# Adapter-conditioned layer norm, shared expert and routed two-choice expert mixture

A Trainium2 kernel in raw Bass, and a series of changes to it. Each change is traced through the code, then its result is given.

Five engine programs share one step numbering, `range(FIRST, NS)`, in which batch-row pair `p` occupies offsets from `base(p)`: adapter matmuls, layer norm, gating and row scatter run beside the shared expert's `gemm1` and `gemm2`. A second loop over `NX` tiles then runs the routed experts on gathered rows and scatter-adds the results to the output. Expert weights pass through units: sync (ScalarE for units 0 and 1) loads `stage`, ScalarE takes absolute sums and the fp16 high half, PE's `unit_bound` transposes and broadcasts the sums, VectorE derives a scale and writes the low half. Units below `EARLY` run at steps given by `START`; the others run every `PACE` chunks of the tile loop. Only counting semaphores order the engines, so a call's place in each program decides what can stand behind an unmet wait.

## The inputs

The reference program's inputs, by name, type and shape:

~~~text
x: float32 [16, 256, 256]
itok_B_0_6: int32 [16]
L0_cond_down_w: float32 [8, 256, 128]
L0_cond_down_b: float32 [8, 128]
L0_cond_up_w: float32 [8, 128, 256]
L0_cond_up_b: float32 [8, 256]
L0_cond_ln_g: float32 [8, 256]
L0_cond_ln_b: float32 [8, 256]
L0_ffn_gate_w: float32 [256, 8]
L0_ffn_gate_b: float32 [8]
L0_ffn_sh_w1: float32 [256, 1024]
L0_ffn_sh_b1: float32 [1024]
L0_ffn_sh_w2: float32 [1024, 256]
L0_ffn_sh_b2: float32 [256]
L0_ffn_ew1: float32 [8, 256, 1024]
L0_ffn_eb1: float32 [8, 1024]
L0_ffn_ew2: float32 [8, 1024, 256]
L0_ffn_eb2: float32 [8, 256]
~~~

## The kernel

This version passes the check below. Parts that the changes do not touch are left out, as marked.

~~~python
import itertools
from contextlib import ExitStack
import concourse.bass as bass
from concourse import mybir
F32 = mybir.dt.float32
F16 = mybir.dt.float16
I32 = mybir.dt.int32
U32 = mybir.dt.uint32
ALU = mybir.AluOpType
ACT = mybir.ActivationFunctionType
AX = mybir.AxisListType
B, S, D = 16, 256, 256
NE, I = 8, 1024
P = 128
NP = B // 2
TS = 256
NF = 2 * B * S // TS
NX = NF - 1 + NE
CAP = B * S + TS
ROWS = NE * CAP + TS
RH = 2 * D + 8
EXPMASK = 0x7F800000
TINY = 1e-30
NOWHERE = 1 << 20
NM = NE + 4
FIRST = -7
NS = 4 * NP
def base(p):
    return 7 * p // 2 + FIRST
def at(s, o):
    return [p for p in range(NP) if s - base(p) == o]
UNITS = [(NE, 0), (NE, 1)] + [(e, m) for e in range(NE) for m in range(2)]
NU = len(UNITS)
EARLY = 6
START = [-7, -5, 23, 25, 27, 29]
PACE = 8
def early(s, d):
    return [u for u in range(EARLY) if s == START[u] + d]
def late(n, c, d):
    return [u for u in range(EARLY, NU) if 4 * n + c - PACE * (u - EARLY) == d]
def adaln_moe(nc, x, xt, ids, wpack, vecs, gnb, gate_w, gate_b, w1, w2, b1, b2, out):
    ctx = ExitStack()
    with ctx:
        def sb(name, shape, dt):
            return ctx.enter_context(nc.sbuf_tensor(name, shape, dt))
        def sem(name):
            return ctx.enter_context(nc.semaphore(name))
        xs_d = nc.dram_tensor("xs_rows", (ROWS, RH // 2), I32, kind="Internal").ap()
        wreg = sb("wreg", [P, NE * 4096], F32)
        hf = sb("hf", [P, 4, 512], F32)
        hh = sb("hh", [P, 2, 4096], F16)
        hl = sb("hl", [P, 2, 4096], F16)
        stage = sb("stage", [P, 2, 2048], F32)
        xT16 = sb("xT16", [P, 3, 2048], F16)
        b2w = sb("b2w", [P, 2, 2, D], F32)
        b2t = sb("b2t", [P, 3, D], F32)
        b2s = sb("b2s", [P, D], F32)
        prm = sb("prm", [P, NE + 1, 16], F32)
        prme = sb("prme", [P, 3, 16], F32)
        ident = sb("ident", [P, P], F32)
        b1t = sb("b1t", [P, NE + 1, 8], F32)
        mxa = sb("mxa", [P, NM], F32)
        sm = sb("sm", [P, 20], F32)
        xgm = sb("xgm", [P, 4, 2, 4], F32)
        wsel = sb("wsel", [P, 4, 3, 2], F32)
        etab = sb("etab", [1, 4 * NX + NE], I32)
        we = wreg[:, :].bitcast(F16)
        weu = we.rearrange("p (e m h n) -> p e m h n", e=NE, m=2, h=2)
        wsh = weu[:, NE - 1, :, :, :]
        def carve(first, end, *sizes):
            ends = list(itertools.accumulate(sizes, initial=first))
            assert ends[-1] <= end, (ends[-1], end)
            return [wreg[:, a:a + n] for a, n in zip(ends, sizes)]
        SLOT = [4096 * i for i in range(NE + 1)]
        xT_, wpk_, zT_, st_, mv_, rs_, gnb_t, gw_, gwh_, gb, mxs, mxd, onesf, idt_, ones_, tri_, half = carve(
            SLOT[2], SLOT[3], 1536, 1540, 512, 24, 16, 48, 32, 16, 16, NE, NM, NM, P, B, 64, 64, 4)
        ups_, gbs_, Mp_, r_iota, base_, Lg_, MX_, EX_, ix_, MQ_, PQ_, pos_, rw_, mgs = carve(
            SLOT[3], SLOT[4], 768, 2048, 64, NE, 16, 64, 64, 64, 64, 128, 64, 24, 32, 4)
        yb_, k_iota, e_iota, j_iota, ltri_, t0_, t3_, zpad_, ge_ = carve(
            SLOT[4], 19408, 2048, NX, NE, 16, 64, 5 * NE, 2 * NX, RH, 128)
        xr_, acc_ = carve(19408, SLOT[7], 3120, 6144)
        tg_, = carve(SLOT[3] + 3500, SLOT[4], NX * NE)
        xT = xT_.rearrange("p (s n) -> p s n", s=3)
        wpk = wpk_[:, 0:1539].rearrange("p (s n) -> p s n", s=3)
        zT = zT_.rearrange("p (s n) -> p s n", s=2)
        st = st_.rearrange("p (i a) -> p i a", a=6)
        mv = mv_.rearrange("p (r i a) -> p r i a", r=2, a=2)
        rs = rs_.rearrange("p (r k i) -> p r k i", r=2, k=6)
        gw = gw_.rearrange("p (k e) -> p k e", k=2)
        gwh = gwh_.bitcast(F16).rearrange("p (k n) -> p k n", k=2)
        idt = idt_[0:1, :].bitcast(I32)
        ups = ups_.rearrange("p (s d) -> p s d", s=3)
        gbs = gbs_.rearrange("p (s q d) -> p s q d", s=4, q=2)
        yb = yb_.rearrange("p (r b n) -> p r b n", r=2, b=2)
        ones, tri = ones_.bitcast(F16), tri_.bitcast(F16)
        Mp = Mp_.bitcast(F16).rearrange("p (r k e) -> p r k e", r=2, e=NE)
        base16 = base_.bitcast(F16)[0:1, 0:32].rearrange("p (i e) -> p i e", e=NE)
        Lg, MX, EX = (a.rearrange("p (r i e) -> p r i e", r=2, e=NE) for a in (Lg_, MX_, EX_))
        ix8 = ix_.bitcast(U32).rearrange("p (r i e) -> p r i e", r=2, e=NE)
        MQ = MQ_.rearrange("p (r i q e) -> p r i q e", r=2, q=2, e=NE)
        PQ = PQ_.rearrange("p (i q e) -> p i q e", q=2, e=NE)
        pos = pos_.bitcast(I32).rearrange("p (r i q) -> p r i q", r=3, q=2)
        rw = rw_.rearrange("p (k i) -> p k i", i=4)
        xr = xr_.bitcast(F16).rearrange("p (r i n) -> p r i n", r=3, n=RH)
        acc = acc_.rearrange("p (r i d) -> p r i d", r=6, d=D)
        zpad = zpad_.bitcast(F16).rearrange("p (j n) -> p j n", j=2)
        ltri = ltri_[0:1, :].rearrange("p (a b) -> p a b", b=NE)
        t0 = t0_[0:1, :].rearrange("p (k e) -> p k e", e=NE)
        t3 = t3_[0:1, :].rearrange("p (k n) -> p k n", n=NX)
        ge = ge_[0:1, :].rearrange("p (a b) -> p a b", b=16)
        tg = tg_[0:1, :].rearrange("p (a b) -> p a b", b=NE)
        H = [ctx.enter_context(nc.psum_tensor(f"H{i}", [P, 512], F32)) for i in range(4)]
        Y = [ctx.enter_context(nc.psum_tensor(f"Y{i}", [P, 512], F32)) for i in range(2)]
        U = ctx.enter_context(nc.psum_tensor("U", [P, 512], F32))
        Z = ctx.enter_context(nc.psum_tensor("Z", [P, 512], F32))
        XS, XI, XM = sm[:, 0:1], sm[:, 1:2], sm[:, 2:3]
        HI_, TMP, WI, HB = sm[:, 3:4], sm[:, 4:5], sm[:, 5:6], sm[:, 6:7]
        XN, GM, TMP2 = sm[:, 7:8], sm[:, 8:9], sm[:, 9:10]
        small_max = sm[0:NM, 10:11]
        GS, GI, LS = sm[:, 11:12], sm[:, 14:15], sm[:, 15:16]
        M = H[3]
        LG = M[:, 0:64].rearrange("p (i n) -> p i n", i=4)
        RANK = M[:, 64:96].rearrange("p (i e) -> p i e", e=NE)
        COUNT = M[:, 96:104]
        def bound(u):
            return (M if u < 2 else U)[:, 0:P]
        def part(u):
            return sm[:, 16 + u % 2:17 + u % 2]
        def scale_of(u):
            return sm[:, 12 + u % 2:13 + u % 2]
        def unit_dst(u):
            ex, m = UNITS[u]
            return wsh[:, m, :, :] if ex == NE else weu[:, ex, m, :, :]
        def xT16_of(p):
            return xT16[:, p % 3, :].rearrange("p (a t) -> p a t", a=4)
        def xTe_of(n):
            return xT16[:, (0, 0, 2)[n % 3], (n % 3 == 1) * 1024:(n % 3 == 1) * 1024 + 1024].rearrange("p (a t) -> p a t", a=4)
# ... lines 138 to 140 left out
        def yo_of(n):
            return (hhw, hlw)[n % 2]
        def acc_of(b):
            return acc[:, b // 2 % 6, 2 * (b % 2):2 * (b % 2) + 2, :]
        def yb_of(b):
            return yb[:, b // 2 % 2, b % 2, :]
        def bc(ap, shape):
            return ap.broadcast_to(shape)
# ... lines 149 to 161 left out
        pe_h, pe_y = sem("pe_h"), sem("pe_y")
        a_z, a_n, a_xh, a_ex, a_g, a_hh, a_sum, a_high = (sem("a_" + n) for n in ("z", "n", "xh", "ex", "g", "hh", "sum", "high"))
        ae_g, ae_prm, ae_b2 = sem("ae_g"), sem("ae_prm"), sem("ae_b2")
        v_own = sem("v_own")
        v_mxs, v_mxd, v_xs, v_gate, v_const, v_zpad = (sem("v_" + n) for n in ("mxs", "mxd", "xs", "gate", "const", "zpad"))
        v_y, v_rs, v_t, v_xl, v_L, v_M, v_sc, v_pos, v_meta = (sem("v_" + n) for n in ("y", "rs", "t", "xl", "L", "M", "sc", "pos", "meta"))
        v_lo, v_acc, v_scale, v_low, v_ptab, v_etab = (sem("v_" + n) for n in ("lo", "acc", "scale", "low", "ptab", "etab"))
        ve_lo, v_yo, v_sel = (sem("v_" + n) for n in ("elo", "yo", "sel"))
        q_set, q_ident, q_tri, q_iota = (sem("q_" + n) for n in ("set", "ident", "tri", "iota"))
# ... lines 171 to 173 left out
        def scattered(eng):
            for i in range(3):
                eng.wait_ge(d_row[i], 16 * 8 * len(range(i, NP, 3)))
        def stored(eng):
            for i in range(6):
                eng.wait_ge(d_out[i], 32 * len(range(i, NP, 6)))
        def stage_source(u):
            ex, m = UNITS[u]
            dst = stage[:, u % 2, :]
            if m == 0:
                return w1[ex].rearrange("(k p) n -> p k n", p=P), dst.rearrange("p (k n) -> p k n", k=2)
            return w2[ex].rearrange("(k p) n -> p k n", p=P), dst.rearrange("p (k n) -> p k n", k=8)
        def sync_program(sp):
            def load_x(p):
                if p >= 6:
                    sp.wait_ge(d_out[p % 6], 32)
                sp.dma_start(acc[:, p % 6, :, :], x[2 * p:2 * p + 2].rearrange("b (j p) d -> p (b j) d", p=P)).then_inc(d_x[p % 6], 16)
            def load_xT(b):
                if b >= 3:
                    sp.wait_ge(p_z, b - 2)
                sp.dma_start(xT[:, b % 3, :], xt[b].rearrange("p k n -> p (k n)")).then_inc(d_xT[b % 3], 16)
            def load_adapter(b):
                if b >= 3:
                    sp.wait_ge(p_up, b - 2)
                    sp.wait_ge(q_xb, b - 2)
                r = sp.value_load(idt[0:1, b:b + 1], min_val=0, max_val=NE - 1)
                sp.dma_start(wpk[:, b % 3, :], wpack[bass.ds(r, 1), :, :].rearrange("a p n -> p (a n)")).then_inc(d_wp[b % 3], 16)
                sp.dma_start(ups[:, b % 3, :], vecs[bass.ds(r, 1), 0:D].broadcast_to([P, D])).then_inc(d_up[b % 3], 16)
            def load_gb(b):
                if b >= 4:
                    sp.wait_ge(q_xn, b - 3)
                r = sp.value_load(idt[0:1, b:b + 1], min_val=0, max_val=NE - 1)
                sp.dma_start(gbs[:, b % 4, :, :].rearrange("p q d -> p (q d)"), vecs[bass.ds(r, 1), D:3 * D].broadcast_to([P, 2 * D])).then_inc(d_gb[b % 4], 16)
            def turn_rows(p):
                sp.wait_ge(v_xl, p + 1)
                if p >= 3:
                    sp.wait_ge(p_h, 8 * (p - 2))
                    sp.wait_ge(p_lg, p - 2)
                for i in range(4):
                    sp.dma_start_transpose(xT16_of(p)[:, :, i * P:(i + 1) * P], xr[:, p % 3, i, 0:2 * D]).then_inc(d_tr[p % 3], 16)
            def load_stage(u):
                if u >= 2:
                    sp.wait_ge(v_low, u - 1)
                src, dst = stage_source(u)
                sp.dma_start(dst, src).then_inc(d_st[u % 2], 16)
            def store_out(b):
                sp.wait_ge(v_acc, b + 1)
                sp.dma_start(out[b].rearrange("(j p) d -> p j d", p=P), acc_of(b)).then_inc(d_out[b // 2 % 6], 16)
            def pad(e):
                r = sp.value_load(etab[0:1, 4 * NX + e:4 * NX + e + 1], min_val=0, max_val=ROWS - TS)
                sp.dma_start(xs_d[bass.ds(r, TS), :].rearrange("(j p) n -> p j n", p=P), zpad[:, :, :].bitcast(I32)).then_inc(d_pad, 16)
            def load_rows(n):
                if n == 0:
                    scattered(sp)
                    sp.wait_ge(d_pad, 16 * (NE + 1))
                if n < 3:
                    sp.wait_ge(p_h, 8 * (NP - 1))
                    sp.wait_ge(p_lg, NP - 1)
                else:
                    sp.wait_ge(pe_h, 4 * (n - 2))
                r = sp.value_load(etab[0:1, NX + n:NX + n + 1], min_val=0, max_val=ROWS - TS)
                sp.dma_start_transpose(xTe_of(n), xs_d[bass.ds(r, TS), 0:D].bitcast(F16)).then_inc(d_xe[n % 3], 16)
                if n >= 4:
                    sp.wait_ge(d_add, 32 * (n - 3))
                sp.dma_start(xgm[:, n % 4, :, :], xs_d[bass.ds(r, TS), D:RH // 2].bitcast(F32).rearrange("(j p) d -> p j d", p=P)).then_inc(d_me[n % 4], 16)
                if n >= 3:
                    sp.wait_ge(q_b2, 3 * (n - 2))
                e = sp.value_load(etab[0:1, n:n + 1], min_val=0, max_val=NE - 1)
                sp.dma_start(b2t[:, n % 3, :], b2[bass.ds(e, 1), :].broadcast_to([P, D])).then_inc(d_b2[n % 3], 16)
            sp.dma_start(idt[:, :], ids.rearrange("(a b) -> a b", a=1)).then_inc(d_ids, 16)
            load_xT(0)
            load_xT(1)
            load_x(0)
            sp.wait_ge(d_ids, 16)
            load_adapter(0)
            load_adapter(1)
            for dst, src in ((gnb_t[:, :], gnb.rearrange("t e (a c) -> (t e a) c", c=32)),
                             (b1t[:, :, :], b1),
                             (gw[:, :, :], gate_w.rearrange("(k p) e -> p k e", p=P)),
                             (gb[:, :], gate_b.rearrange("(a e) -> a e", a=1).broadcast_to([P, NE]))):
                sp.dma_start(dst, src, allow_slow_non_contiguous=True).then_inc(d_small, 16)
            load_gb(0)
            load_gb(1)
            load_xT(2)
            load_adapter(2)
            load_x(1)
            sp.wait_ge(v_zpad, 1)
            sp.dma_start(xs_d[NE * CAP:ROWS, :].rearrange("(j p) n -> p j n", p=P), zpad[:, :, :].bitcast(I32)).then_inc(d_pad, 16)
            sp.dma_start(b2s[:, :], b2[NE:NE + 1, :].broadcast_to([P, D])).then_inc(d_b2s, 16)
            for s in range(FIRST, NS):
                for p in at(s, 6):
                    turn_rows(p)
                for p in at(s, -2):
                    if p >= 2:
                        load_x(p)
                for p in at(s, -1):
                    if p >= 1:
                        load_xT(2 * p + 1)
                        load_gb(2 * p)
                        load_gb(2 * p + 1)
                        load_adapter(2 * p + 1)
                for p in at(s, 0):
                    if p + 1 < NP:
                        load_xT(2 * p + 2) if p else None
                for p in at(s, 2):
                    if 2 * p + 4 <= 2 * NP and p + 1 < NP and p:
                        load_adapter(2 * p + 2)
                if s >= 6 and s % 2 == 0:
                    store_out((s - 6) // 2)
                for u in range(2, EARLY):
                    if s == START[u] - 2:
                        load_stage(u)
                if s == 26:
                    sp.wait_ge(v_ptab, 1)
                    for e in range(NE):
                        pad(e)
                if s == 27:
                    sp.wait_ge(v_etab, 1)
                if s == 30:
                    for n in range(2):
                        load_rows(n)
            load_stage(EARLY)
            for b in range(B - 3, B):
                store_out(b)
            for n in range(NX + 1):
                if n + 2 < NX:
                    load_rows(n + 2)
                for c in range(4):
                    for u in late(n, c, -4):
                        load_stage(u)
            sp.wait_ge(d_add, 32 * NX)
        def gpsimd_program(pool):
            pool.memset(ident[:, :], 0.0).then_inc(q_set, 1)
            pool.memset(ones[:, :], 1.0).then_inc(q_set, 1)
            pool.memset(onesf[:, :], 1.0).then_inc(q_set, 1)
            pool.memset(half[:, :], -0.5).then_inc(q_set, 1)
            pool.wait_ge(q_set, 4)
            pool.affine_select(out=ident[:, :], in_=ident[:, :], compare_op=ALU.not_equal, fill=1.0, base=0,
                               pattern=[[-1, P]], channel_multiplier=1).then_inc(q_ident, 1)
            pool.affine_select(out=tri[:, :], in_=ones[:, :], compare_op=ALU.is_gt, fill=0.0, base=0,
                               pattern=[[1, P]], channel_multiplier=-1).then_inc(q_tri, 1)
            pool.iota(t3_[:, 0:NX].bitcast(I32), pattern=[[1, NX]], base=0, channel_multiplier=0).then_inc(q_iota, 1)
            def xb(b):
                pool.wait_ge(d_up[b % 3], 16 * (b // 3 + 1))
                pool.wait_ge(d_x[b // 2 % 6], 16 * (b // 12 + 1))
                if b >= 4:
                    pool.wait_ge(v_xl, b // 2 - 1)
                    pool.wait_ge(q_acc, b - 3)
                    pool.wait_ge(a_xh, b // 2 - 1)
                pool.tensor_tensor(yb_of(b).rearrange("p (j d) -> p j d", j=2), acc_of(b),
                                   bc(ups[:, b % 3, :].unsqueeze(1), [P, 2, D]), ALU.add).then_inc(q_xb, 1)
            def root(p):
                pool.wait_ge(v_var, p + 1)
                pool.tensor_tensor(rs[:, p % 2, 1, :], rs[:, p % 2, 0, :], half[:, :], ALU.pow).then_inc(q_root, 1)
            def rows(b):
                pool.wait_ge(v_t, b + 1)
                y = yb_of(b).rearrange("p (j d) -> p j d", j=2)
                pool.tensor_tensor(y, y, bc(gbs[:, b % 4, 1:2, :], [P, 2, D]), ALU.add).then_inc(q_xn, 1)
            def residual(b):
                pool.wait_ge(q_xn, b + 1)
                pool.tensor_tensor(acc_of(b), acc_of(b), yb_of(b).rearrange("p (j d) -> p j d", j=2), ALU.add).then_inc(q_acc, 1)
            def tokens(p):
                if p >= 3:
                    pool.wait_ge(d_row[p % 3], 16 * 8 * (p // 3))
                pool.iota(xr[:, p % 3, :, 2 * D + 6:RH].bitcast(I32), pattern=[[P, 4], [0, 1]], base=512 * p, channel_multiplier=1).then_inc(q_tok, 1)
            def scatter(p, i):
                pool.wait_ge(v_pos, p + 1)
                pool.wait_ge(v_meta, p + 1)
                pool.wait_ge(v_xl, p + 1)
                pool.wait_ge(q_tok, p + 1)
                for q in range(2):
                    pool.indirect_dma_start(xs_d, bass.IndirectOffsetOnAxis(pos[:, p % 3, i, q:q + 1], 0), xr[:, p % 3, i, :].bitcast(I32), None).then_inc(d_row[p % 3], 16)
            for s in range(FIRST, NS):
                for p in at(s, 10):
                    scatter(p, 2)
                    scatter(p, 3)
                for p in at(s, 3):
                    root(p)
                for p in at(s, 5):
                    rows(2 * p)
                    rows(2 * p + 1)
                for p in at(s, 0):
                    xb(2 * p)
                for p in at(s, 1):
                    xb(2 * p + 1)
                for p in at(s, 6):
                    residual(2 * p)
                    residual(2 * p + 1)
                    tokens(p)
                for p in at(s, 9):
                    scatter(p, 0)
                    scatter(p, 1)
# ... lines 366 to 375 left out
            def add_rows(n):
                pool.wait_ge(v_yo, n + 1)
                if n:
                    pool.wait_ge(d_add, 32 * n)
                for j in range(2):
                    pool.indirect_dma_start(out_rows, bass.IndirectOffsetOnAxis(xgm[:, n % 4, j, 3:4].bitcast(I32), 0), yo_of(n)[:, j, :],
                                            None, bounds_check=B * S - 1, oob_is_err=False, compute_op=ALU.add).then_inc(d_add, 16)
            weigh_bias(0)
# ... lines 384 to 388 left out
        def scalar_program(act):
# ... lines 390 to 392 left out
            def relu(b):
                act.wait_ge(p_z, b + 1)
                if b >= 2:
                    act.wait_ge(p_up, b - 1)
                act.activation(zT[:, b % 2, :], Z[:, 0:256], ACT.Relu, bias=wpk[:, b % 3, 512:513]).then_inc(a_z, 1)
            def norm(p):
                act.wait_ge(v_rs, p + 1)
                r = rs[:, p % 2, :, :]
                for i in range(4):
                    y = yb[:, p % 2, i // 2, i % 2 * D:(i % 2 + 1) * D]
                    act.activation(y, y, ACT.Identity, bias=r[:, 5, i:i + 1], scale=r[:, 4, i:i + 1]).then_inc(a_n, 1)
            def high_rows(p):
                act.wait_ge(q_xn, 2 * p + 2)
                act.wait_ge(v_xs, 1)
                if p >= 3:
                    act.wait_ge(d_row[p % 3], 16 * 8 * (p // 3))
                    act.wait_ge(d_tr[p % 3], 16 * 4 * (p // 3))
                act.activation(xr[:, p % 3, :, 0:D], yb[:, p % 2, :, :].rearrange("p b (j d) -> p (b j) d", j=2), ACT.Copy, scale=XS).then_inc(a_xh, 1)
            def exps(p):
                act.wait_ge(v_sc, p + 1)
                act.activation(EX[:, p % 2, :, :], EX[:, p % 2, :, :], ACT.Exp).then_inc(a_ex, 1)
            def unit_out_free(u):
                ex, m = UNITS[u]
                if m == 0 and ex == 2:
                    act.wait_ge(v_xl, NP)
                    act.wait_ge(q_acc, B)
                    act.wait_ge(p_up, B)
# ... lines 420 to 426 left out
            def unit_sums(u):
                unit_out_free(u)
                act.wait_ge(d_st[u % 2], 16 * (u // 2 + 1))
                if u >= 2:
                    act.wait_ge(p_sum, u - 1)
                act.activation(unit_dst(u)[:, 0, :], stage[:, u % 2, :], ACT.Abs, accum_out=part(u)).then_inc(a_sum, 1)
            def unit_high(u):
                act.wait_ge(a_sum, u + 1)
                act.wait_ge(v_scale, u + 1)
                act.activation(unit_dst(u)[:, 0, :], stage[:, u % 2, :], ACT.Copy, scale=scale_of(u)).then_inc(a_high, 1)
            def gelu(t, c):
                g = 8 * t + c
                pr = prm[:, NE, :]
                act.wait_ge(p_h, g + 1)
                act.wait_ge(v_scale, 2)
                if g >= 4:
                    act.wait_ge(v_lo, (g - 4) // 2 + 1)
                act.activation(hf[:, g % 4, :], H[g % 3][:, :], ACT.Gelu_apprx_tanh, bias=pr[:, c:c + 1], scale=pr[:, 8:9]).then_inc(a_g, 1)
            def high_h(t, q):
                pr = prm[:, NE, :]
                g = 8 * t + 2 * q
                act.wait_ge(a_g, g + 2)
                if t >= 2:
                    act.wait_ge(p_y, 2 * (t - 1))
                act.activation(hh[:, t % 2, q * 1024:(q + 1) * 1024], hf[:, g % 4:g % 4 + 2, :].rearrange("p a n -> p (a n)"), ACT.Copy, scale=pr[:, 9:10]).then_inc(a_hh, 1)
            for s in range(FIRST, NS):
                t, q = s // 4, s % 4
                if s >= 0:
                    gelu(t, 2 * q)
                    gelu(t, 2 * q + 1)
                    high_h(t, q)
                for p in at(s, 5):
                    high_rows(p)
                for p in at(s, 8):
                    exps(p)
                for p in at(s, 4):
                    norm(p)
                for p in at(s, 0):
                    relu(2 * p)
                for p in at(s, 1):
                    relu(2 * p + 1)
                for u in early(s, 1):
                    unit_high(u)
                for u in early(s, 0):
                    unit_sums(u)
            def gelu_tile(n, c):
# ... lines 473 to 480 left out
                if n:
                    act.wait_ge(ve_lo, 4 * (n - 1) + c + 1)
                else:
                    act.wait_ge(v_lo, 4 * NP)
                for half in range(2):
                    ch = 2 * c + half
                    act.activation(hf[:, c, half * 256:(half + 1) * 256], H[c][:, half * 256:(half + 1) * 256],
                                   ACT.Gelu_apprx_tanh, bias=pr[:, ch:ch + 1], scale=pr[:, 8:9]).then_inc(ae_g, 1)
            def first_bias(n):
                act.wait_ge(v_sel, n + 1)
                if n:
                    act.wait_ge(q_b2, 3 * n)
                else:
                    act.wait_ge(d_b2s, 16)
                for j in range(2):
                    act.activation(b2f[:, j, :], b2s[:, :], ACT.Copy, scale=wsel[:, n % 4, 2, j:j + 1]).then_inc(ae_b2, 1)
            for n in range(NX):
                for c in range(4):
                    gelu_tile(n, c)
                    if c == 1 and n:
                        first_bias(n - 1)
                    for u in late(n, c, 3):
                        unit_high(u)
                    for u in late(n, c, 0):
                        unit_sums(u)
            first_bias(NX - 1)
        def vector_program(dve):
            own = itertools.count(1)
            def pow2(src, inverse, scale, tmp=TMP):
                dve.tensor_scalar(tmp.bitcast(I32), src.bitcast(I32), EXPMASK, None, ALU.bitwise_and).then_inc(v_own, 1)
                dve.wait_ge(v_own, next(own))
                dve.tensor_scalar(inverse, tmp, TINY, 2.0 ** -14, ALU.max, ALU.mult).then_inc(v_own, 1)
                dve.wait_ge(v_own, next(own))
                return dve.reciprocal(scale, inverse)
# ... lines 515 to 548 left out
            def gate_halves():
                pow2(mxa[:, NE + 3:NE + 4], GI, GS, TMP2).then_inc(v_own, 1)
                dve.wait_ge(v_own, next(own))
                dve.tensor_scalar(LS, GI, XI, None, ALU.mult).then_inc(v_own, 1)
                next(own)
                dve.tensor_scalar(gwh[:, :, 0:NE], gw[:, :, :], GS, None, ALU.mult).then_inc(v_own, 1)
                dve.wait_ge(v_own, next(own))
                dve.scalar_tensor_tensor(gwh[:, :, NE:2 * NE], gw[:, :, :], GS, gwh[:, :, 0:NE], ALU.mult, ALU.subtract).then_inc(v_gate, 1)
# ... lines 557 to 565 left out
            def unit_scale(u):
# ... lines 567 to 573 left out
                if m == 0:
# ... lines 575 to 578 left out
                    pow2(HB, HI_, pr[:, 9:10], TMP2).then_inc(v_scale, 1)
                else:
                    dve.tensor_scalar(pr[:, 10:11], WI, HI_, None, ALU.mult).then_inc(v_scale, 1)
                dve.wait_ge(v_scale, u + 1)
            def unit_low(u):
                dve.wait_ge(a_high, u + 1)
                dve.scalar_tensor_tensor(unit_dst(u)[:, 1, :], stage[:, u % 2, :], scale_of(u), unit_dst(u)[:, 0, :],
                                         ALU.mult, ALU.subtract).then_inc(v_low, 1)
            def statistics(b):
                dve.wait_ge(p_up, b + 1)
# ... lines 589 to 600 left out
            def variances(p, n):
                dve.wait_ge(v_own, n)
                dve.tensor_scalar(rs[:, p % 2, 0, :], mv[:, p % 2, :, 1], 1e-5, None, ALU.add).then_inc(v_var, 1)
# ... lines 604 to 613 left out
            def gain(b):
                dve.wait_ge(a_n, 2 * b + 2)
                dve.wait_ge(d_gb[b % 4], 16 * (b // 4 + 1))
                y = yb_of(b).rearrange("p (j d) -> p j d", j=2)
                dve.tensor_tensor(y, y, bc(gbs[:, b % 4, 0:1, :], [P, 2, D]), ALU.mult).then_inc(v_t, 1)
            def low_rows(p):
                dve.wait_ge(a_xh, p + 1)
                dve.scalar_tensor_tensor(xr[:, p % 3, :, D:2 * D], yb[:, p % 2, :, :].rearrange("p b (j d) -> p (b j) d", j=2), XS,
                                         xr[:, p % 3, :, 0:D], ALU.mult, ALU.subtract).then_inc(v_xl, 1)
            def choose(p):
                r = p % 2
                L = Lg[:, r, :, :]
# ... lines 626 to 727 left out
            def shared_rows(b):
                pr = prm[:, NE, :]
                dve.wait_ge(p_y, b + 1)
                dve.wait_ge(q_acc, b + 1)
                a = acc_of(b).rearrange("p j d -> p (j d)")
                dve.scalar_tensor_tensor(a, Y[b % 2][:, :], pr[:, 10:11], a, ALU.mult, ALU.add).then_inc(v_acc, 1)
            for s in range(FIRST, NS):
                t, q = s // 4, s % 4
                if s >= 6 and s % 2 == 0:
                    shared_rows((s - 6) // 2)
                for p in at(s, 6):
                    low_rows(p)
                for p in at(s, 4):
                    roots(p)
                for p in at(s, 5):
                    gain(2 * p)
                    gain(2 * p + 1)
                for p in at(s, 9):
                    place(p)
                    weigh(p)
                for p in at(s, 8):
                    choose(p)
                for p in at(s, 2):
                    statistics(2 * p)
                for p in at(s, 3):
                    variances(p, statistics(2 * p + 1))
                if s == 27:
                    tables()
                if s == FIRST:
                    gate_halves()
                    constants()
                for u in early(s, 2):
                    unit_low(u)
                for u in early(s, 1):
                    unit_scale(u)
                if s >= 0:
                    low_h(t, q)
            def split_h(n, c):
                pr = prme[:, n % 3, :]
                dst = slice(c * 512, (c + 1) * 512)
                if n >= 2:
                    dve.wait_ge(pe_y, n - 1)
                else:
                    dve.wait_ge(p_y, B - 2 + 2 * n)
                dve.wait_ge(ae_g, 8 * n + 2 * c + 2)
# ... lines 773 to 776 left out
            def select(n):
                pr, w, m = prme[:, n % 3, :], wsel[:, n % 4, :, :], xgm[:, n % 4, :, :]
                dve.wait_ge(d_me[n % 4], 16 * (n // 4 + 1))
                dve.wait_ge(ae_prm, n + 1)
# ... lines 781 to 800 left out
            for n in range(NX + 1):
                if n < NX:
                    for c in range(4):
                        split_h(n, c)
                        for u in late(n, c, 4):
                            unit_low(u)
                        for u in late(n, c, 2):
                            unit_scale(u)
                        if n == 0 and c == 0:
# ... lines 810 to 816 left out
        def tensor_program(pe):
# ... lines 818 to 822 left out
            pe.matmul(U[:, 128:128 + NM], onesf[0:NM, :], mxd[0:NM, :], start=True, stop=True).then_inc(p_mxb, 1)
            def unit_bound(u):
                pe.wait_ge(a_sum, u + 1)
                if u:
                    pe.wait_ge(v_scale, u)
                if u == 2:
                    pe.wait_ge(v_y, B)
                pe.matmul(bound(u), part(u).broadcast_to([P, P]), ident[:, :], start=True, stop=True).then_inc(p_sum, 1)
            def down(b):
                pe.wait_ge(d_wp[b % 3], 16 * (b // 3 + 1))
                pe.wait_ge(d_xT[b % 3], 16 * (b // 3 + 1))
                if b:
                    pe.wait_ge(a_z, b)
                for k in range(2):
                    t = pe.matmul(Z[:, 0:256], wpk[:, b % 3, k * P:(k + 1) * P], xT[:, b % 3, k * 256:(k + 1) * 256],
                                  start=k == 0, stop=k == 1)
                t.then_inc(p_z, 1)
            def up(b):
                pe.wait_ge(a_z, b + 1)
                if b:
                    pe.wait_ge(v_y, b)
                else:
                    pe.wait_ge(v_xs, 1)
                for j in range(2):
                    t = pe.matmul(U[:, j * D:(j + 1) * D], zT[:, b % 2, j * P:(j + 1) * P], wpk[:, b % 3, 256:512], start=True, stop=True)
                t.then_inc(p_up, 1)
            def logits(p):
                pe.wait_ge(d_tr[p % 3], 16 * 4 * (p // 3 + 1))
                pe.wait_ge(v_gate, 1)
                if p:
                    pe.wait_ge(v_pos, p)
                else:
                    pe.wait_ge(v_scale, 2)
                xp = xT16_of(p)
                for i in range(4):
                    for k in range(2):
                        pe.matmul(LG[:, i, :], xp[:, k, i * P:(i + 1) * P], gwh[:, k, 0:2 * NE], start=k == 0, stop=False, skip_group_check=True)
                    for k in range(2):
                        t = pe.matmul(LG[:, i, 0:NE], xp[:, 2 + k, i * P:(i + 1) * P], gwh[:, k, 0:NE], start=False, stop=k == 1, skip_group_check=True)
                t.then_inc(p_lg, 1)
            def rank(p):
                r = p % 2
                pe.wait_ge(v_M, p + 1)
                pe.wait_ge(v_const, 1)
                pe.wait_ge(v_L, p + 1)
                if p == 0:
                    pe.wait_ge(q_tri, 1)
                pe.matmul(RANK, ones[0:1, :], base16, start=True, stop=False)
                pe.matmul(RANK, tri[:, :], Mp[:, r, 3:7, :], start=False, stop=False)
                for k in range(3):
                    pe.matmul(RANK, ones[:, :], Mp[:, r, k:k + 4, :], start=False, stop=False)
                t = pe.matmul(RANK, ones[:, :], bc(Mp[:, r, 7:8, :], [P, 4, NE]), start=False, stop=True)
                t.then_inc(p_rank, 1)
            def total():
                pe.wait_ge(v_pos, NP)
                pe.matmul(COUNT, ones[:, :], Mp[:, NP % 2, 7, :], start=True, stop=True).then_inc(p_cnt, 1)
            def gemm1(t, c):
                g = 8 * t + c
                if c == 0:
                    pe.wait_ge(d_tr[t % 3], 16 * 4 * (t // 3 + 1))
                    if t == 0:
                        pe.wait_ge(v_low, 1)
                if g >= 3:
                    pe.wait_ge(a_g, g - 2)
                xp = xT16_of(t)
                for n, (k, h, a) in enumerate((k, h, a) for k in range(2) for h, a in ((0, 0), (0, 2), (1, 0))):
                    m = pe.matmul(H[g % 3][:, :], wsh[:, 0, h, k * 1024 + c * P:k * 1024 + c * P + P], xp[:, a + k, :], start=n == 0, stop=n == 5)
                m.then_inc(p_h, 1)
            def gemm2(t, j):
                pe.wait_ge(v_lo, 4 * t + 4)
                b = 2 * t + j // 2
                if j % 2 == 0 and b >= 2:
                    pe.wait_ge(v_acc, b - 1)
                if t == 0 and j == 0:
                    pe.wait_ge(v_low, 2)
                for c in range(8):
                    for n, (hx, h) in enumerate(((hh, 0), (hh, 1), (hl, 0))):
                        m = pe.matmul(Y[b % 2][:, j % 2 * D:(j % 2 + 1) * D], hx[:, t % 2, c * 512 + j * P:c * 512 + (j + 1) * P],
                                      wsh[:, 1, h, c * D:(c + 1) * D], start=c == 0 and n == 0, stop=c == 7 and n == 2)
                if j % 2:
                    m.then_inc(p_y, 1)
            for s in range(FIRST, NS):
                t, q = s // 4, s % 4
                if s >= 0:
                    gemm1(t, 2 * q)
                    gemm1(t, 2 * q + 1)
                for p in at(s, 8):
                    rank(p)
                for p in at(s, 7):
                    logits(p)
                for p in at(s, 1):
                    up(2 * p)
                    down(2 * p + 1)
                for p in at(s, 2):
                    up(2 * p + 1)
                for p in at(s, 0):
                    down(2 * p)
                for u in early(s, 0):
                    unit_bound(u)
                if s == 26:
                    total()
                if s >= 4:
                    gemm2(t - 1, q)
            def expert_gemm1(n, e):
                pe.wait_ge(d_xe[n % 3], 16 * (n // 3 + 1))
                xp = xTe_of(n)
                for c in range(4):
                    if n:
                        pe.wait_ge(ae_g, 8 * (n - 1) + 2 * c + 2)
                    else:
                        pe.wait_ge(a_g, 8 * NP)
                    for half in range(2):
                        col = (2 * c + half) * P
                        for i, (k, h, a) in enumerate((k, h, a) for k in range(2) for h, a in ((0, 0), (0, 2), (1, 0))):
                            m = pe.matmul(H[c][:, half * 256:(half + 1) * 256], we[:, bass.ds(e + h * 2048 + k * 1024 + col, P)],
                                          xp[:, a + k, :], start=i == 0, stop=i == 5)
                    m.then_inc(pe_h, 1)
                    for u in late(n, c, 1):
                        unit_bound(u)
            def expert_gemm2(n, e):
                pe.wait_ge(ve_lo, 4 * n + 4)
                if n >= 2:
                    pe.wait_ge(v_yo, n - 1)
                else:
                    pe.wait_ge(v_acc, B - 1 + n)
                for j in range(2):
                    for c in range(8):
                        for i, (hx, h) in enumerate(((hh, 0), (hh, 1), (hl, 0))):
                            m = pe.matmul(Y[n % 2][:, j * D:(j + 1) * D], hx[:, n % 2, c * 256 + j * P:c * 256 + (j + 1) * P],
                                          we[:, bass.ds(e + 4096 + h * 2048 + c * D, D)], start=c == 0 and i == 0, stop=c == 7 and i == 2)
                m.then_inc(pe_y, 1)
            pe.wait_ge(v_etab, 1)
            slot = None
            for n in range(NX + 1):
                before = slot
                if n < NX:
                    ready = pe.value_load(etab[0:1, 3 * NX + n:3 * NX + n + 1], min_val=4, max_val=2 * NE + 2)
                    slot = pe.value_load(etab[0:1, 2 * NX + n:2 * NX + n + 1], min_val=0, max_val=8192 * (NE - 1))
                    pe.wait_ge(v_low, ready)
                    expert_gemm1(n, slot)
                if n == 0:
                    for j in range(4):
                        gemm2(NP - 1, j)
                else:
                    expert_gemm2(n - 1, before)
        block = ctx.enter_context(nc.Block())
        block.sync(sync_program)
        block.gpsimd(gpsimd_program)
        block.scalar(scalar_program)
        block.vector(vector_program)
        block.tensor(tensor_program)
def kernel(**inputs):
    import numpy as np
    import concourse.bacc as bacc
    from concourse.bass_utils import run_bass_kernel_spmd
    g = {k: np.ascontiguousarray(v) for k, v in inputs.items()}
    wd, wu = g["L0_cond_down_w"], g["L0_cond_up_w"]
    lay = {
        "x": g["x"],
        "xt": g["x"].reshape(B, S, 2, P).transpose(0, 3, 2, 1),
        "ids": g["itok_B_0_6"],
        "wpack": np.concatenate([wd[:, 0:P, :], wd[:, P:2 * P, :], wu, g["L0_cond_down_b"][:, :, None]], axis=2),
        "vecs": np.concatenate([g["L0_cond_up_b"], g["L0_cond_ln_g"], g["L0_cond_ln_b"]], axis=1),
        "gnb": np.stack([g["L0_cond_ln_g"], g["L0_cond_ln_b"]]),
        "gate_w": g["L0_ffn_gate_w"],
        "gate_b": g["L0_ffn_gate_b"],
        "w1": np.concatenate([g["L0_ffn_ew1"], g["L0_ffn_sh_w1"][None]]),
        "w2": np.concatenate([g["L0_ffn_ew2"], g["L0_ffn_sh_w2"][None]]),
        "b1": np.concatenate([g["L0_ffn_eb1"], g["L0_ffn_sh_b1"][None]]).reshape(NE + 1, I // P, P).transpose(2, 0, 1),
        "b2": np.concatenate([g["L0_ffn_eb2"], g["L0_ffn_sh_b2"][None]]),
    }
    nc = bacc.Bacc("TRN2", target_bir_lowering=False, num_devices=1)
    arrays, args = {}, []
    for name, a in lay.items():
        arrays[f"in_{name}"] = np.ascontiguousarray(a)
        args.append(nc.dram_tensor(f"in_{name}", a.shape, mybir.dt.from_np(a.dtype), kind="ExternalInput").ap())
    args.append(nc.dram_tensor("out_y", (B, S, D), F32, kind="ExternalOutput").ap())
    adaln_moe(nc, *args)
    r = run_bass_kernel_spmd(nc, [arrays], core_ids=[0])
    return r.results[0]["out_y"]
~~~

## The check

Each version is built for the chip and then run in the instruction-level simulator with its race detector on. The run must end, and the outputs must be finite and agree with the reference within bounds. A version can fail by a data race (a PSUM bank conflict among them), a semaphore race, a deadlock, NaN or inf, wrong values, a read of memory that it has not written, or a refusal by the build. The simulator fills memory that was never written with NaN and refuses most reads of bytes that still belong to an earlier tile.

## Change 1, to the kernel above

~~~diff
--- before.py
+++ after.py
@@ -906,7 +906,7 @@
                 if s >= 0:
                     gemm1(t, 2 * q)
                     gemm1(t, 2 * q + 1)
-                for p in at(s, 8):
+                for p in at(s, 9):
                     rank(p)
                 for p in at(s, 7):
                     logits(p)
@@ -917,9 +917,9 @@
                     up(2 * p + 1)
                 for p in at(s, 0):
                     down(2 * p)
-                for u in early(s, 0):
+                for u in early(s, 1 if s < 4 else 2):
                     unit_bound(u)
-                if s == 26:
+                if s == 28:
                     total()
                 if s >= 4:
                     gemm2(t - 1, q)
@@ -937,7 +937,7 @@
                             m = pe.matmul(H[c][:, half * 256:(half + 1) * 256], we[:, bass.ds(e + h * 2048 + k * 1024 + col, P)],
                                           xp[:, a + k, :], start=i == 0, stop=i == 5)
                     m.then_inc(pe_h, 1)
-                    for u in late(n, c, 1):
+                    for u in late(n, c, 3):
                         unit_bound(u)
             def expert_gemm2(n, e):
                 pe.wait_ge(ve_lo, 4 * n + 4)
~~~

In `tensor_program`, `rank` moves one step later, the early `unit_bound` calls move one or two steps later, `total` moves from step 26 to 28, and the late `unit_bound` moves two chunks later. Two things are to be checked: whether PE reaches `total` and `unit_bound` without needing vector work queued behind `tables` or `unit_scale`, and whether `rank(p)` needs nothing queued behind `place(p)`.

`unit_scale` for units 2 to 5 stands at vector steps 24, 26, 28 and 30; `unit_bound` now stands at PE steps 25, 27, 29 and 31. Ahead of unit 3's, `gemm2(5, 2)` needs `v_acc` 10, from `shared_rows(9)` at step 24, and `gemm1(6, 7)` needs `a_g` 53. That gelu needs `v_lo` 25, and `low_h`, called once a step, reaches it at step 24; the gelu stands in ScalarE's step 26 ahead of `unit_high(3)`, which waits for that same scale. Units 2, 4 and 5 clear likewise. `total` passes `gemm1(7, 1)`, which needs `a_g` 55 and so `v_lo` 26, reached at step 25. `gemm2(6, 0)` needs `v_lo` 28, behind `tables()`, but follows `total()` in step 28.

The late `unit_bound(u)` stays in its tile and passes chunks 2 and 3, with `ae_g` thresholds `8n - 2` and `8n`. ScalarE raises those before the `unit_sums(u)` that `a_sum` already awaits; tile 0 repeats one `a_g` wait.

`base(p + 2)` is `base(p) + 7`, so `statistics(2p + 4)` falls on `place(p)`'s step, behind it. `up(2p + 5)` needs it there, yet PE issues `rank` before `up`. Every engine advances.

Verdict: it passes the check.

Result: the version passed the check.

## Change 2, to the kernel above

~~~diff
--- before.py
+++ after.py
@@ -32,7 +32,7 @@
 UNITS = [(NE, 0), (NE, 1)] + [(e, m) for e in range(NE) for m in range(2)]
 NU = len(UNITS)
 EARLY = 6
-START = [-7, -5, 23, 25, 27, 29]
+START = [-7, -5, 24, 26, 28, 30]
 PACE = 8
 def early(s, d):
     return [u for u in range(EARLY) if s == START[u] + d]
~~~

The change starts each of units 2 to 5 one step later in the shared-expert loop. Two things are to be checked: whether every `early(s, d)` call for unit 5, `unit_low` included, falls on a step inside `range(FIRST, NS)`, and whether `load_stage(4)` and `load_stage(5)` are still issued before `unit_sums` waits on `d_st`, given sync's waits on `v_low`, `v_ptab` and `v_etab`.

`START[5]` is 30, so `unit_sums(5)` and `unit_bound(5)` run at step 30, `unit_high(5)` and `unit_scale(5)` at 31. `unit_low(5)` needs `s == 32`, while `range(FIRST, NS)` ends at 31, and `late` begins at unit 6. Nothing calls it.

Sync issues `load_stage(4)` at step 26 ahead of the `v_ptab` wait, once `unit_low(2)` has made `v_low` 3. `load_stage(5)` comes at step 28, with `v_low` 4 from `unit_low(3)`, two steps before `unit_sums(5)`. That place holds.

`UNITS[5]` is `(1, 1)`, so the missing half is `weu[:, 1, 1, 1, :]`, columns 7168 to 8191 of `wreg`. The `carve` regions start at `SLOT[2]`, 8192, so they do not fill it either. `v_low` counts calls, not units: `unit_low(6)` supplies the sixth increment, which should have vouched for expert 1. `expert_gemm2` on an expert 1 tile then reads `we` at `e + 4096 + h * 2048` with `h` 1, bytes never written. `v_low` also ends at 17, below `ready`'s maximum of 18, but tiles go in expert order, so expert 1's read comes first.

Verdict: it reads memory that it has not written, or goes out of bounds.

Result: the version read memory that it had not written, or went out of bounds.

~~~text
RuntimeError: Attempt to read data for sbuf tensor wreg (id: 6) accessed memory that's uninitialized
~~~

## Change 3, to the kernel above

~~~diff
--- before.py
+++ after.py
@@ -32,7 +32,7 @@
 UNITS = [(NE, 0), (NE, 1)] + [(e, m) for e in range(NE) for m in range(2)]
 NU = len(UNITS)
 EARLY = 6
-START = [-7, -5, 23, 25, 27, 29]
+START = [-7, -5, 24, 26, 28, 30]
 PACE = 8
 def early(s, d):
     return [u for u in range(EARLY) if s == START[u] + d]
@@ -292,7 +292,6 @@
                 if s == 30:
                     for n in range(2):
                         load_rows(n)
-            load_stage(EARLY)
             for b in range(B - 3, B):
                 store_out(b)
             for n in range(NX + 1):
~~~

The change starts each of units 2 to 5 one step later and deletes the `load_stage(EARLY)` call that follows sync's main loop. Two things are to be checked: whether `late(n, c, -4)` issues `load_stage` for unit 6 at some `n` and `c` of the tile loop, and whether `unit_low(5)` falls on a step inside `range(FIRST, NS)`.

`late(n, c, -4)` yields unit 6 only where `4 * n + c` is -4, which no tile has, and the main loop's `range(2, EARLY)` stops at unit 5. With the call deleted, unit 6 is never loaded. Units 0, 2 and 4 leave `d_st[0]` at 48; after `gelu_tile(0, 0)`, ScalarE's `unit_sums(6)` waits for 64.

The next load on that semaphore is `load_stage(8)`, at `n` 3 of sync's tile loop. Before it, `store_out(14)` needs `v_acc` 15. `shared_rows(14)` needs `p_y` 15, and PE's step loop ends with 14, at `gemm2(6, 3)`. `gemm2(7, 1)` follows `expert_gemm1(0)`, where `unit_bound(6)` after chunk 1 needs `a_sum` 7. It is 6, and the seventh is ScalarE's stopped `unit_sums(6)`. VectorE stops too: `split_h(0, 1)` needs `ae_g` 4 and has 2. The circle is closed.

`START[5]` 30 puts `unit_low(5)` at step 32, outside the loop, so the low half of expert 1's `w2` stays unwritten. No `expert_gemm2` runs before `expert_gemm1(1)`, so the stall in tile 0 comes first.

Verdict: it deadlocks.

Result: the version deadlocked.

~~~text
DeadlockException: Deadlock detected!
simulate(): machine quiescent with 7 timeline(s) still parked — deadlock:
  Core 0: ACT waits for SP, SP waits for DVE, DVE waits for ACT.
  Core 0: ACT is stuck at I-4087 (EventSemaphore, just before kernel.py:431): d_st0 (Sem137) is 48 and must be >= 64. SP I-1133 (DMACopy, kernel.py:218) would add 16, but comes 52 instructions after I-977, where SP is stuck; 4 more instructions would add to it.
  Core 0: SP is stuck at I-977 (DMACopy, kernel.py:221): v_acc (Sem189) is 14 and must be >= 15. DVE I-6611 (TensorScalarPtr, kernel.py:732) would add 1, but comes 18 instructions after I-6578, where DVE is stuck; 1 more instruction would add to it.
[cut]
~~~

## Change 4, to the kernel above

~~~diff
--- before.py
+++ after.py
@@ -906,6 +906,8 @@
                 if s >= 0:
                     gemm1(t, 2 * q)
                     gemm1(t, 2 * q + 1)
+                for u in early(s, 0):
+                    unit_bound(u)
                 for p in at(s, 8):
                     rank(p)
                 for p in at(s, 7):
@@ -917,8 +919,6 @@
                     up(2 * p + 1)
                 for p in at(s, 0):
                     down(2 * p)
-                for u in early(s, 0):
-                    unit_bound(u)
                 if s == 26:
                     total()
                 if s >= 4:
@@ -930,7 +930,7 @@
                     if n:
                         pe.wait_ge(ae_g, 8 * (n - 1) + 2 * c + 2)
                     else:
-                        pe.wait_ge(a_g, 8 * NP)
+                        pe.wait_ge(a_g, 8 * NP - 3 + c)
                     for half in range(2):
                         col = (2 * c + half) * P
                         for i, (k, h, a) in enumerate((k, h, a) for k in range(2) for h, a in ((0, 0), (0, 2), (1, 0))):
@@ -957,8 +957,8 @@
                 before = slot
                 if n < NX:
                     ready = pe.value_load(etab[0:1, 3 * NX + n:3 * NX + n + 1], min_val=4, max_val=2 * NE + 2)
+                    pe.wait_ge(v_low, ready)
                     slot = pe.value_load(etab[0:1, 2 * NX + n:2 * NX + n + 1], min_val=0, max_val=8192 * (NE - 1))
-                    pe.wait_ge(v_low, ready)
                     expert_gemm1(n, slot)
                 if n == 0:
                     for j in range(4):
~~~

The change moves the early `unit_bound` ahead of `rank`, `logits`, `up` and `down`, makes the first tile's `a_g` threshold depend on `c`, and waits on `v_low` before loading `slot`. Two things are to be checked: whether `a_sum` can reach `unit_bound(0)`'s threshold before `down(0)` raises `p_z`, and whether `8 * NP - 3 + c` covers the last `gelu` read of each `H[c]`.

`START[0]` and `base(0)` are both -7, so PE's first step holds `unit_bound(0)` and `down(0)`, now in that order. `unit_bound(0)` waits for `a_sum` 1, raised by ScalarE's `unit_sums(0)`. In ScalarE's step -7, `relu(0)` stands before `unit_sums(0)` and waits for `p_z` 1. Only `down` raises `p_z`, and `down(0)` is behind PE's stopped wait. With `a_sum` 0 and `p_z` 0, PE waits for ScalarE and ScalarE for PE. Sync joins them at `load_xT(3)`, which also needs `p_z` 1; `p_sum` stays 0.

The new threshold gives 61, 62, 63 and 64 for chunks 0 to 3. `gemm1` writes `H[g % 3]`, so the last gelu reads are `g` 63 for `H[0]`, 61 for `H[1]` and 62 for `H[2]`, needing counts 64, 62 and 63. Chunk 0 accepts 61 and may overwrite `H[0]` before `gelu` 63 reads it, a second fault. It lies in the tile loop, which PE never enters. Waiting on `v_low` before loading `slot` only reorders two PE operations. The program deadlocks in its first step.

Verdict: it deadlocks.

Result: the version deadlocked.

~~~text
DeadlockException: Deadlock detected!
simulate(): machine quiescent with 23 timeline(s) still parked — deadlock:
  core 0 I-156: parked on SemWait { wait: SyncWait { sync_type: semaphore, id: 153, ant_name: Some("p_z"), wait_mode: sem_ge_imm, wait_value: Some(1), wait_reg: None }, receive_overhead_ns: 0 }
  core 0 I-2428: parked on SemWait { wait: SyncWait { sync_type: semaphore, id: 207, ant_name: Some("v_var"), wait_mode: sem_ge_imm, wait_value: Some(1), wait_reg: None }, receive_overhead_ns: 35 }
  core 0 I-2430: parked on DeviceAcquire { device: Engine { engine: Pool, component: WAIT_STAGE }, role: OTHER, parts: DeviceParts { mask: 65535, mode: 0 } }
[cut]
~~~
